# A change to a kernel

A Trainium2 kernel in raw Bass. Each change is traced through the code before it is run; then its result is given, and at the end why.

## The inputs

The reference program's inputs, by name, type and shape:

~~~text
x: float32 [8, 100, 256]
ctx_512: float32 [8, 361, 128]
L0_attn_Wk: float32 [256, 256]
L0_attn_bk: float32 [256]
L0_attn_Wv: float32 [256, 1024]
L0_attn_bv: float32 [1024]
L0_attn_Wf: float32 [1024, 256]
L0_attn_bf: float32 [256]
L0_xattn_Wq: float32 [256, 256]
L0_xattn_bq: float32 [256]
L0_xattn_Wk: float32 [128, 256]
L0_xattn_bk: float32 [256]
L0_xattn_Wv: float32 [128, 256]
L0_xattn_bv: float32 [256]
L0_ffn_W_shared: float32 [256, 256]
L0_ffn_b_shared: float32 [256]
L0_ffn_W_experts: float32 [8, 256, 256]
L0_ffn_b_experts: float32 [8, 256]
L0_ffn_W_router: float32 [8, 256]
L0_ffn_b_router: float32 [8]
L1_attn_w_qkv: float32 [768, 256]
L1_attn_w_proj: float32 [256, 256]
L1_attn_b_proj: float32 [256]
L1_xattn_Wq: float32 [256, 256]
L1_xattn_bq: float32 [256]
L1_xattn_Wk: float32 [128, 256]
L1_xattn_bk: float32 [256]
L1_xattn_Wv: float32 [128, 256]
L1_xattn_bv: float32 [256]
L1_xattn_Wo: float32 [256, 256]
L1_xattn_bo: float32 [256]
L1_ffn_centroids: float32 [8, 256]
L1_ffn_routing_bias: float32 [8]
L1_ffn_Wfc_r: float32 [8, 1024, 256]
L1_ffn_Wproj_r: float32 [8, 256, 1024]
L1_ffn_Wfc_sh: float32 [2, 1024, 256]
L1_ffn_Wproj_sh: float32 [2, 256, 1024]
L2_attn_w_qkv: float32 [256, 768]
L2_attn_b_qkv: float32 [768]
L2_attn_w_proj: float32 [256, 256]
L2_attn_b_proj: float32 [256]
L2_xattn_Wq: float32 [256, 1024]
L2_xattn_Wk: float32 [128, 1024]
L2_xattn_Wv: float32 [128, 1024]
L2_xattn_Wo: float32 [1024, 256]
L2_xattn_bo: float32 [256]
L2_ffn_w1_w: float32 [1024, 256]
L2_ffn_w1_s: float32 [1024]
L2_ffn_w2_w: float32 [1024, 256]
L2_ffn_w2_s: float32 [1024]
L2_ffn_h1_w: float32 [1024, 1024]
L2_ffn_h1_s: float32 [1024]
L2_ffn_h2_w: float32 [1024, 1024]
L2_ffn_h2_s: float32 [1024]
L2_ffn_w3_w: float32 [256, 1024]
L2_ffn_w3_s: float32 [256]
L3_attn_Wq: float32 [256, 256]
L3_attn_Wk: float32 [256, 64]
L3_attn_Wv: float32 [256, 64]
L3_attn_Wo: float32 [256, 256]
L3_xattn_Wq: float32 [256, 256]
L3_xattn_Wkv: float32 [512, 128]
L3_xattn_Wo: float32 [256, 256]
L3_ffn_gru_w_ih: float32 [3072, 256]
L3_ffn_gru_w_hh: float32 [3072, 1024]
L3_ffn_expr_w: float32 [1024, 256]
L3_ffn_ctx_w: float32 [1024, 256]
L3_ffn_ctx_b: float32 [1024]
L3_ffn_gate_w: float32 [8, 512, 256]
L3_ffn_up_w: float32 [8, 512, 256]
L3_ffn_down_w: float32 [8, 256, 512]
L3_ffn_shared_gate_w: float32 [512, 256]
L3_ffn_shared_up_w: float32 [512, 256]
L3_ffn_shared_down_w: float32 [256, 512]
~~~

## The kernel

This version passes the check below. Parts that the changes do not touch are left out, as marked.

~~~python
from contextlib import ExitStack, contextmanager
import numpy as np
import concourse.bass as bass
from concourse import mybir
F32 = mybir.dt.float32
I32 = mybir.dt.int32
ACT = mybir.ActivationFunctionType
ALU = mybir.AluOpType
AX = mybir.AxisListType.X
B, S, D, E = 8, 100, 256, 8
T = B * S
P = 128
C = D // P
NK, KR, KC = 361, 121, 3
NKP = KR * KC
CTX = 128
H = 16
HD = D // H
F1, E1 = 1024, 10
F2 = 1024
# ... lines 21 to 26 stand in the diff
def packing(*items):
# ... lines 28 to 34 left out
WA, WA_N = packing(
# ... lines 36 to 53 left out
AT_FW2 = 27900
AT_PJ3 = 31996
AT_FW = 34300
AT_WORK2 = 38396
AT_W12 = 39304
# ... lines 59 to 70 left out
class Count:
    def __init__(self, eng, sems):
        self.eng, self.sems = eng, sems
        self.before, self.now = dict(d_evac=2, a_evac=2), {}
        self.lap, self.per, self.parity = None, {}, {"d": 0, "a": 0}
    def add(self, key, n=1):
        self.now[key] = self.now.get(key, 0) + n
        return self.now[key]
# ... lines 79 to 86 left out
    def wait(self, key, n):
        self.eng.wait_ge(self.sems[key], self.value(key, n))
# ... lines 89 to 102 left out
        self.now, self.lap, self.per = {}, None, {}
def build(nc, dram, out):
    with ExitStack() as ctx:
        def sb(name, shape):
            return ctx.enter_context(nc.sbuf_tensor(name, shape, F32))
        def scratch(name, shape):
            return nc.dram_tensor(name, shape, F32, kind="Internal").ap()
        X = sb("X", [S, B * D])
        XN = sb("XN", [S, B * D])
        XNT = sb("XNT", [P, C, T])
        const = sb("const_sb", [P, CONST_N])
        arena = sb("arena", [P, ARENA])
# ... lines 115 to 118 left out
        small = sb("small", [S, 16, B, E])
# ... lines 120 to 123 left out
        peaks2 = sb("peaks2", [S, 3, 4, 2])
# ... lines 125 to 132 stand in the diff
            at, n = pack[name]
# ... lines 134 to 140 left out
        ident, ones, ones8 = cst("ident"), cst("ones"), cst("ones8")[0:1, :]
# ... lines 142 to 153 left out
        def block_of(at_, *dims):
            n_ = int(np.prod(dims))
# ... lines 156 to 169 stand in the diff
        pair_y = block_of(AT_PAIRS + 3328, 2, D)
# ... lines 171 to 187 left out
        g0 = 30720
        def gru(n):
            nonlocal g0
            a = arena[:, g0:g0 + n]
            g0 += n
# ... lines 193 to 204 stand in the diff
        xw_out = gru(2 * 3072).rearrange("p (i n) -> p i n", i=2)
        cb = gru(1024)
# ... lines 207 to 222 stand in the diff
            if start is not None:
# ... lines 224 to 293 left out
        assert 7168 <= at - B * NKP and at <= AT_WC, at
        names = (
# ... lines 296 to 309 stand in the diff
        RING = {"d": 4, "a": 6}
        MARK = {}
# ... lines 312 to 318 left out
        def before(table, ph, i, own=0):
# ... lines 320 to 328 left out
        def columns_of(b, n=1):
# ... lines 330 to 341 left out
        EXACT = ((0, 121), (121, 241), (241, 361))
# ... lines 343 to 353 left out
        def _(pe):
# ... lines 355 to 362 left out
            def full(ring, last):
                last.then_inc(sem[ring + "_full"], 1)
                n.add(ring + "_full")
# ... lines 366 to 371 left out
            def tokens(ring, parts, cols, bias=None):
                u, k = open_unit(ring)
                for i, (a, b) in enumerate(parts):
                    last = nc.tensor.matmul(u[0:S, 0:cols], a, b, start=i == 0, stop=bias is None and i == len(parts) - 1)
                if bias is not None:
                    last = nc.tensor.matmul(u[0:S, 0:cols], ones[0:1, 0:S], bias, start=False, stop=True)
                full(ring, last)
                return k
            passed = {}
            def wait(name, value):
                if passed.get(name, 0) < value:
                    pe.wait_ge(sem[name], value)
                    passed[name] = value
# ... lines 385 to 743 left out
            def stream(ph):
                for i in range(-3, items_of(ph) + 2):
                    if i == (-1 if ph == "C" else -3):
                        wait("set_done", 1 + "ABC".index(ph))
                    now, then = kind_of(ph, i), kind_of(ph, i + 1)
                    past, later = kind_of(ph, i - 1), kind_of(ph, i + 2)
# ... lines 750 to 812 left out
            def all_features(ring, parts, half):
                u, k = open_unit(ring)
                for i, (w, x) in enumerate(parts):
                    last = nc.tensor.matmul(u[:, 0:HALF], w, x[:, half * HALF:(half + 1) * HALF],
# ... lines 817 to 825 stand in the diff
                    for kk in range(C):
                        last = nc.tensor.matmul(u[0:S, b * E:(b + 1) * E], XNT[:, kk, b * S:(b + 1) * S], w[:, kk, :],
                                                start=kk == 0, stop=kk == C - 1)
                full("d", last)
# ... lines 830 to 836 left out
            def sort_pairs(stage):
# ... lines 838 to 840 left out
                for b in range(B - 1):
                    later = u[0:S, (b + 1) * E:B * E].rearrange("p (b e) -> p b e", e=E)
# ... lines 843 to 880 left out
            pe.wait_ge(sem["l_shared"], 16)
# ... lines 882 to 885 left out
            pe.wait_ge(sem["l_shared"], 32)
# ... lines 887 to 923 left out
            pe.wait_ge(sem["l_w3"], 32)
            down(h0T, w3, 8)
            pe.wait_ge(sem["l_wc"], 16)
            pe.wait_ge(sem["l_ctxs"], 48)
# ... lines 928 to 942 stand in the diff
            pe.wait_ge(sem["l_cw"], 32)
            pe.wait_ge(sem["zeroed"], 1)
            u, k = open_unit("d")
            for j in range(4):
                for kk in range(C):
                    nc.tensor.matmul(u[32 * j:32 * j + 32, 0:256], mean[:, kk, :], cw[:, kk, 256 * j:256 * j + 256],
                                     start=kk == 0, stop=False, skip_group_check=True)
                last = nc.tensor.matmul(u[32 * j:32 * j + 32, 0:256], ones8, cb[0:1, 256 * j:256 * j + 256],
                                        start=False, stop=True, skip_group_check=True)
# ... lines 952 to 957 stand in the diff
                for ub in blocks:
                    for j in range(4):
                        last = nc.tensor.matmul(banks[32 * j:32 * j + 32, 2 * c + i, 0:384].rearrange("p (g n) -> p g n", g=3),
# ... lines 961 to 963 left out
            pe.wait_ge(sem["l_whh"], 16 * 32)
            with pe.Fori(0, S // 2) as t:
                for i in range(2):
                    pe.wait_ge(sem["h_turned"], 4 * t + 2 * i + 1)
                    gates(i, 0, (0, 1, 2, 3), opens=True)
                    gates(i, 1, (0, 1), opens=True)
                    pe.wait_ge(sem["h_turned"], 4 * t + 2 * i + 2)
# ... lines 971 to 984 stand in the diff
                    u, k = open_unit(ring)
# ... lines 986 to 1004 left out
            pe.wait_ge(sem["l_up%d" % shared_slot], load_of(1, shared_slot))
# ... lines 1006 to 1012 left out
            for t in range(PAIR_TILES + 1):
# ... lines 1014 to 1016 left out
                    ups.append(gated_up(t))
# ... lines 1018 to 1024 stand in the diff
            def take():
                n.next("a_full")
                bank = RING["a"] + n.parity["a"]
                n.parity["a"] ^= 1
                n.add("a_evac")
                return banks[:, bank, :]
            def evac(dst, rows, cols, func=ACT.Copy, scale=1.0):
                nc.scalar.activation(dst, like(dst, take()[0:rows, 0:cols]), func, scale=scale).then_inc(sem["a_evac"], 1)
# ... lines 1033 to 1036 left out
            def evacuate(dst, rows, cols, *key, func=ACT.Copy, bias=0.0, scale=1.0):
                u, evac_ = taken(*key)
                nc.scalar.activation(dst, u[0:rows, 0:cols], func, bias=bias, scale=scale).then_inc(sem[evac_], 1)
            def group_work(ph, i, r):
                qA = mem[ph].get("qA")
                for s, kind in enumerate(KINDS[ph]):
                    for g in range(2):
# ... lines 1044 to 1048 left out
                        if kind == "band" and (at_, r) == (0, 3):
                            u, evac_ = taken(ph, s, g, "v")
                            dst = vS[0:S, 4 * g:4 * g + 4, :].rearrange("p b (j e) -> p b j e", j=4)[:, :, :, 0:HD]
# ... lines 1052 to 1090 left out
            def keys_of(ph, i, c):
                if kind_of(ph, i) == "whole":
                    dst, bias = k1[:, i % 2, c, :], wa("x_bk")[:, c:c + 1]
# ... lines 1094 to 1203 left out
            def turned_all():
                for b in range(B):
                    evac(XNT[:, :, b * S:(b + 1) * S], P, 2 * S)
# ... lines 1207 to 1227 left out
            for f in range(8):
                for half in range(2):
                    if 2 * f + half >= 2:
                        n.wait("d_evac", gated + 2 * f + half - 1)
                    u = take()
                    nc.scalar.activation(silu2[:, half, :], u[:, 0:HALF], ACT.Silu, scale=s2[:, 0, f:f + 1]
                                         ).then_inc(sem["a_evac"], 1)
            for i in range(16):
                dst = h1T if i < 8 else h0T
                for half in range(2):
                    u = take()
                    nc.scalar.activation(dst[:, i % 8, half * HALF:(half + 1) * HALF], u[:, 0:HALF], ACT.Gelu,
# ... lines 1240 to 1253 stand in the diff
                    for c in range(2):
                        k = 2 * i + c + 1
                        us = slice(c * P, (c + 1) * P)
                        act.wait_ge(sem["pre"], 4 * t + k)
                        nc.scalar.activation(rz[:, c, :], pre[:, c, :], ACT.Sigmoid).then_inc(sem["rz_done"], 1)
# ... lines 1259 to 1270 stand in the diff
            gated = n.got("d_evac")
            def gated_features(i):
                u = take()
                if i >= 2:
                    n.wait("d_evac", gated + i - 1 + (1 if i >= 4 else 0))
                nc.scalar.activation(silu3[:, i % 2, :], u[:, 0:HALF], ACT.Silu).then_inc(sem["a_evac"], 1)
            for i in range(2):
                gated_features(i)
            n.wait("gate_d", n.add("gate_d"))
            nc.scalar.activation(small[:, 12, :, 0], small[:, 11, :, 0], ACT.Exp).then_inc(sem["gate_e"], 1)
# ... lines 1281 to 1286 left out
        def _(dve):
            n = Count(dve, sem)
            steps = [0]
            def step(ins):
                steps[0] += 1
                ins.then_inc(sem["v_step"], 1)
                dve.wait_ge(sem["v_step"], steps[0])
            def settle():
                step(nc.vector.memset(idle[:, 0:1], 0.0))
            signals = [1]
            def signal(key, by=1):
                signals[0] += 1
                nc.vector.memset(idle[:, signals[0]:signals[0] + 1], 0.0).then_inc(sem[key], by)
# ... lines 1300 to 1308 left out
            def take():
                n.next("d_full")
                bank = RING["d"] + n.parity["d"]
                n.parity["d"] ^= 1
                n.add("d_evac")
                return banks[:, bank, :]
            def emptied(last):
                last.then_inc(sem["d_evac"], 1)
# ... lines 1317 to 1320 left out
            def evac(dst, rows, cols):
                emptied(nc.vector.tensor_copy(dst, like(dst, take()[0:rows, 0:cols])))
# ... lines 1323 to 1583 left out
            nc.vector.memset(stats[:, :, :], 0.0).then_inc(sem["d_evac"], 2)
            nc.vector.memset(small[:, :, :, :], 0.0).then_inc(sem["a_evac"], 2)
            nc.vector.memset(banks[:, 6:8, 4 * S:416], 0.0).then_inc(sem["psum_set"], 1)
            settle()
            dve.wait_ge(sem["l_x"], 16)
# ... lines 1589 to 1609 left out
            def phase_over():
                signal("phase")
# ... lines 1612 to 1644 left out
            def shared_rows(then=None):
                for b in range(B):
                    xs = X[:, b * D:(b + 1) * D]
                    emptied(nc.vector.tensor_tensor(xs, xs, take()[0:S, 0:D], ALU.add))
                    if then is not None:
                        own()
                        then(b)
                own()
            def pair_tiles(stage):
                def turned(t):
                    dve.wait_ge(sem["xt_full"], stage * PAIR_TILES + t + 1)
                    nc.vector.tensor_copy(pair_xT[:, t % 2].rearrange("p k t -> p (k t)"), banks[:, t % 2, 0:D]).then_inc(sem["xt_evac"], 1)
                turned(0)
                for t in range(PAIR_TILES + 1):
# ... lines 1659 to 1664 left out
                    if t >= 1:
                        k = t - 1
                        u = take()
                        if k >= 2:
# ... lines 1669 to 1675 stand in the diff
                        for b in range(2 * g, 2 * g + 2):
# ... lines 1677 to 1682 stand in the diff
            sort_tables()
            dve.wait_ge(sem["l_rb"], 32)
            u = take()
# ... lines 1686 to 1688 left out
            n.wait("d_evac", n.got("d_evac"))
# ... lines 1690 to 1712 left out
            dve.wait_ge(sem["l_w3"], 32)
# ... lines 1714 to 1721 left out
            phase_over()
            norm_all()
# ... lines 1724 to 1737 stand in the diff
                    own()
                    step(nc.vector.memset(xin[:, :, :, :], 0.0))
# ... lines 1740 to 1796 stand in the diff
            step(nc.vector.tensor_scalar(t(2), dots[:, 0], 1e-12, None, ALU.max))
            step(nc.vector.reciprocal(t(3), t(2)))
            step(nc.vector.tensor_tensor(t(4), dots[:, 0], t(3), ALU.mult))
            step(nc.vector.tensor_scalar(t(4), t(4), 1e-8, None, ALU.max))
            step(nc.vector.tensor_scalar(t(5), dots[:, 1], 1e-8, None, ALU.max))
            step(nc.vector.tensor_tensor(t(4), t(4), t(5), ALU.mult))
            step(nc.vector.reciprocal(t(5), t(4)))
# ... lines 1804 to 1829 stand in the diff
                n.next("a_evac")
                emptied(nc.vector.tensor_tensor(h3[:, i // 2, i % 2 * HALF:i % 2 * HALF + HALF], take()[:, 0:HALF], silu3[:, i % 2, :], ALU.mult))
# ... lines 1832 to 1834 left out
            shares(B)
# ... lines 1836 to 1843 stand in the diff
            def step(ins):
                steps[0] += 1
                ins.then_inc(sem["g_step"], 1)
                pool.wait_ge(sem["g_step"], steps[0])
# ... lines 1848 to 1929 left out
        def _(sp):
            def load(dst, name, s, n=16):
                sp.dma_start(dst, dram[name]).then_inc(sem[s], n)
# ... lines 1933 to 1937 left out
            def row_of(name):
                at_, n_ = WA[name]
# ... lines 1940 to 1960 left out
            for b in range(B):
                _, _, evac_, value = unit_of(("A", "pv", 3 * B + b))
                sp.wait_ge(sem[evac_], value)
                sp.dma_start(turned_rows[b], XNT[:, :, columns_of(b)]).then_inc(sem["o_turn"], 16)
# ... lines 1965 to 1969 left out
            fcs = dram["fc"].rearrange("(e p) n -> e p n", e=E1)
# ... lines 1971 to 1979 stand in the diff
            sp.dma_start(arena[:, 0:WB_USED], dram["WB"][:, 0:WB_USED]).then_inc(sem["l_wb"], 16)
# ... lines 1981 to 1984 left out
            sp.dma_start(mem["B"]["ctx"], ctx_rows).then_inc(sem["l_ctxs"], 16)
            sp.wait_ge(sem["l_wb"], 48)
            sp.dma_start(arena[16:17, WB["wo"][0]:WB["wo"][0] + D], bias_of("r_bo")).then_inc(sem["l_wb"], 16)
            def expert_of(t):
                return sp.value_load(tiles_i[0:1, t:t + 1], min_val=0, max_val=E - 1)
            def load_up(stage, t):
                if t == 1 and stage == 0:
                    sp.wait_ge(sem["a_full"], MARK["shared1_up"])
                if t == shared_slot and stage == 1:
                    sp.wait_ge(sem["d_full"], MARK["shared3_up"])
# ... lines 1995 to 2001 stand in the diff
                    sp.wait_ge(sem["d_full"], MARK["shared1_down"])
# ... lines 2003 to 2009 stand in the diff
                    sp.wait_ge(sem["xt_full"], stage * PAIR_TILES + t - 2)
# ... lines 2011 to 2031 left out
            gus = dram["gu"].rearrange("(e p) n -> e p n", e=E3)
            dns = dram["dn"].rearrange("(e p) n -> e p n", e=E3)
# ... lines 2034 to 2043 left out
                sp.dma_start(mem["C"]["ctx"], ctx_rows).then_inc(sem["l_ctxs"], 16)
# ... lines 2045 to 2056 left out
            for i in range(16):
                if i >= 4:
                    sp.wait_ge(sem["a_evac"], MARK["slots"][i - 4])
# ... lines 2060 to 2062 left out
            sp.wait_ge(sem["phase"], 4)
            load(arena[:, 24576:30720], "wih", "l_gru")
# ... lines 2065 to 2113 stand in the diff
                sp.dma_start(out[4 * g:4 * g + 4].rearrange("b s d -> s b d"), X[:, 4 * g * D:4 * g * D + 4 * D].rearrange("s (b d) -> s b d", b=4)
# ... lines 2115 to 2151 left out
def layouts(a):
# ... lines 2153 to 2177 left out
    each = lambda m: np.repeat(m.reshape(D, 4, HD), 4, axis=1).reshape(D, D)
# ... lines 2179 to 2195 left out
    return dict(
        const=pack(CONST, CONST_N, constants()), x=a["x"], ctxT=context.reshape(B * CTX, NKP),
        WA=pack(WA, WA_N, wa), WB=pack(WB, WB_N, wb), WC=pack(WC, WC_N, wc),
# ... lines 2199 to 2205 left out
        ew=rows_first(t("expr_w").T), gu=np.concatenate(gate_up, 0),
        dn=stack(list(t("down_w")) + [t("shared_down_w")]))
def kernel(**inputs):
# ... lines 2209 to 2212 left out
    dram = {name: nc.dram_tensor(name, m.shape, F32, kind="ExternalInput").ap() for name, m in arrays.items()}
# ... lines 2214 to 2216 left out
~~~

## The check

Each version is built for the chip and then run in the instruction-level simulator with its race detector on. The run must end, and the outputs must be finite and agree with the reference within bounds. A version can fail by a data race, a semaphore race, a deadlock, NaN or inf, wrong values, a read of memory that it has not written, or a refusal by the build. The simulator fills memory that was never written with NaN and refuses most reads of bytes that still belong to an earlier tile.

## Change 1, to the kernel above

~~~diff
--- before.py
+++ after.py
@@ -21,6 +21,9 @@
 F3, E3 = 512, 9
 G, ED = 1024, 128
 HALF = T // 2
+LAP = 10
+LAPS = S // LAP
+ROWS = LAP * B
 TILES = -(-T // P)
 EPS = 1e-5
 MASKED = -1e30
@@ -125,8 +128,10 @@
         rbias = sb("rbias", [S, E])
         banks = ctx.enter_context(nc.psum_tensor("banks", [P, 8, 512], F32))
         turned = scratch("turned", (B, D * S))
-        history = scratch("history", (B, S, G))
-        xw = scratch("xw", (T, 3 * G))
+        history = scratch("history", (S, B, G))
+        xw = scratch("xw", ((S + 2) * B, 3 * G))
+        shown = scratch("shown", (T, G))
+        score_rows = scratch("score_rows", (T, E))
         pair_rows = scratch("pair_rows", (PAIR_TILES * P, D))
         pair_outs = scratch("pair_outs", (PAIR_TILES * P, D))
         def cut(pack, base, name, *dims):
@@ -156,14 +161,15 @@
             names_ = "abc"[:len(dims)]
             a = arena[:, at_:at_ + n_]
             return a if len(dims) == 1 else a.rearrange("p (%s) -> p %s" % (" ".join(names_), " ".join(names_)), **dict(zip(names_[:-1], dims)))
-        up_at = (AT_W12, AT_FW, AT_FW2)
-        down_at = (AT_W12 + 2048, AT_FW + 2048, AT_PJ3)
-        up_w = [block_of(a_, 2, 1024) for a_ in up_at]
-        gate_up_w = [block_of(a_, 2, 2, 512) for a_ in up_at]
-        held_down = block_of(AT_PJ3 + 1024, 4, D)
+        up_at = ((AT_W12, AT_FW, AT_FW2), (0, 3072, 6144))
+        down_at = ((AT_W12 + 2048, AT_FW + 2048, AT_PJ3), (2048, 5120, 8192))
+        held_at = 9216
+        up_w = [block_of(a_, 2, 1024) for a_ in up_at[0]]
+        gate_up_w = [block_of(a_, 2, 2, 512) for a_ in up_at[1]]
+        held_down = block_of(held_at, 4, D)
         shared_slot = PAIR_TILES % 3
-        small_down_w = [block_of(a_, 4, D) for a_ in down_at]
-        down_w = [block_of(a_, 8, D) for a_ in down_at]
+        down_w = [block_of(a_, 8, D) for a_ in down_at[0]]
+        small_down_w = [block_of(a_, 4, D) for a_ in down_at[1]]
         pair_x = block_of(AT_PAIRS, 3, D)
         pair_xT = block_of(AT_PAIRS + 768, 2, C, P)
         pair_h = block_of(AT_PAIRS + 1280, 2, 8, P)
@@ -193,12 +199,15 @@
             return a
         h = gru(512).rearrange("p (i n) -> p i n", i=2)
         hT = gru(512).rearrange("p (i n) -> p i n", i=2)
+        pre_at = g0
         pre = gru(512).rearrange("p (c n) -> p c n", c=2)
         rz = gru(512).rearrange("p (c n) -> p c n", c=2)
         omz = gru(256)
         zh = gru(256)
         cand = gru(256)
         t1 = gru(256)
+        pre_on = arena[:, pre_at:g0]
+        assert g0 - pre_at == 2048
         mean = gru(64).rearrange("p (k q) -> p k q", k=2)
         warm = gru(8)
         xin = gru(2 * 768).rearrange("p (i g n) -> p i g n", i=2, g=3)
@@ -207,16 +216,17 @@
         assert g0 <= ARENA, g0
         cw = xw_out[:, 1, 0:2048].rearrange("p (k g) -> p k g", k=2)
         wih_flat = arena[:, 24576:30720].rearrange("p (k n) -> p k n", k=2)
-        ew = arena[:, 0:2048].rearrange("p (k g) -> p k g", k=2)
-        R = arena[0:S, 2048:2048 + 2 * G].rearrange("p (i g) -> p i g", i=2)
-        ex = arena[0:S, 4096:4096 + G]
-        prod = arena[0:S, 5120:5120 + G]
-        dots = arena[0:S, 6144:6144 + 3 * B * E].rearrange("p (q b e) -> p q b e", q=3, b=B)
-        gram = arena[0:S, 6400:6400 + 512].rearrange("p (b q) -> p b q", b=B)
-        gsq = arena[0:S, 6912:6912 + 512].rearrange("p (b q) -> p b q", b=B)
-        pen = arena[0:S, 7424:7424 + 16]
-        h3 = arena[:, 8192:8192 + 3200].rearrange("p (f t) -> p f t", f=4)
-        silu3 = arena[:, 12288:12288 + 800].rearrange("p (r t) -> p r t", r=2)
+        ew = pre_on.rearrange("p (k g) -> p k g", k=2)
+        seen = arena[0:ROWS, 24576:25600]
+        expr = arena[0:ROWS, 25600:26624]
+        prod = arena[0:ROWS, 26624:28672].rearrange("p (i g) -> p i g", i=2)
+        gram = arena[0:ROWS, 28672:29312].rearrange("p (c q) -> p c q", c=LAPS)
+        gsq = arena[0:ROWS, 29312:29952].rearrange("p (c q) -> p c q", c=LAPS)
+        dots = arena[0:ROWS, 29952:30192].rearrange("p (q c e) -> p q c e", q=3, c=LAPS)
+        pen = arena[0:S, 30192:30208]
+        tabs = arena[0:ROWS, 14300:15260].rearrange("p (i c e) -> p i c e", i=12, c=LAPS)
+        h3 = arena[:, 10240:13440].rearrange("p (f t) -> p f t", f=4)
+        silu3 = arena[:, 13440:14240].rearrange("p (r t) -> p r t", r=2)
         at = 0
         def room(n, start=None):
             nonlocal at
@@ -296,14 +306,14 @@
             "d_full", "d_evac", "a_full", "a_evac",
             "xn", "root_in", "root_out", "gate_d", "gate_e", "turn0", "turn1", "v_step", "a_step", "silu", "phase", "raw",
             "gates0", "gates1", "pre", "rz_done", "n_in", "n_done", "h_new", "h_turned", "xw0", "xw1", "l_x0", "l_x1", "l_whh",
-            "pen_in", "R_used", "zeroed",
+            "pen_in", "seen_used", "expr_used", "scored", "zeroed",
             "m_full0", "m_full1", "m_evac0", "m_evac1", "sc_full", "sc_free", "t_full", "t_masked", "t_free", "t_free_d", "ln", "known", "rotated", "set_open", "set_done", "y_set", "psum_set", "g_step", "peaks", "scaled", "divided", "gelu", "gates_ready", "doubled",
             "l_ctxs", "l_wo", "l_wa0", "l_small",
             "picked", "placed", "tiles_known", "zero_set", "xt_full", "xt_evac", "y_ready",
             "l_zero", "l_sorted", "l_held", "l_up0", "l_up1", "l_up2", "l_down0", "l_down1", "l_down2", "l_shared",
             "l_px0", "l_px1", "l_px2", "l_py0", "l_py1", "l_back0", "l_back1", "l_back2", "l_back3",
             "l_const", "l_x", "l_wa", "l_wb", "l_wc", "l_rb", "l_w2", "l_s0", "l_s1",
-            "l_s2", "l_s3", "l_w3", "l_gru", "l_cw", "l_h0", "l_h1", "l_gu", "l_dn", "l_ew", "l_R0", "l_R1",
+            "l_s2", "l_s3", "l_w3", "l_gru", "l_cw", "l_h0", "l_h1", "l_gu", "l_dn", "l_ew", "l_seen", "l_expr", "l_pad", "l_score",
             "o_turn", "l_out")
         sem = {name: ctx.enter_context(nc.semaphore(name)) for name in names}
         block = ctx.enter_context(nc.Block())
@@ -817,9 +827,9 @@
                                             start=i == 0, stop=i == len(parts) - 1)
                 full(ring, last)
                 return k
-            def down(hid, w, chunks):
+            def down(hid, w, chunks, of=columns_of):
                 for b in range(B):
-                    tokens("d", [(hid[:, f, b * S:(b + 1) * S], w[:, f, :]) for f in range(chunks)], D)
+                    tokens("d", [(hid[:, f, of(b)], w[:, f, :]) for f in range(chunks)], D)
             def router_rows(w):
                 u, _ = open_unit("d")
                 for b in range(B):
@@ -928,15 +938,16 @@
             pe.wait_ge(sem["l_wo"], 16 * 24)
             stream("C")
             turn_all()
-            def input_gates(i):
+            def token_products(i, w, units):
                 rows = min(P, T - i * P)
-                for q in range(6):
+                for q in range(units):
                     ring = "ad"[q % 2]
                     u, k = open_unit(ring)
                     for kk in range(C):
-                        last = nc.tensor.matmul(u[0:rows, :], XNT[:, kk, i * P:i * P + rows], wih_flat[:, kk, 512 * q:512 * q + 512],
-                                                start=kk == 0, stop=kk == C - 1)
+                        last = nc.tensor.matmul(u[0:rows, :], XNT[:, kk, i * P:i * P + rows], w[:, kk, 512 * q:512 * q + 512], start=kk == 0, stop=kk == C - 1)
                     full(ring, last)
+            def input_gates(i):
+                token_products(i, wih_flat, 6)
             MARK["xw"] = {key: n.value(key, n.got(key)) for key in ("d_evac", "a_evac")}
             pe.wait_ge(sem["l_gru"], 16)
             input_gates(0)
@@ -952,6 +963,9 @@
             full("d", last)
             for i in range(1, TILES):
                 input_gates(i)
+            pe.wait_ge(sem["l_ew"], 16)
+            for i in range(TILES):
+                token_products(i, ew, 2)
             evacuated("a")
             evacuated("d")
             def gates(i, c, blocks, opens=False):
@@ -971,14 +985,9 @@
                     gates(i, 0, (4, 5, 6, 7)).then_inc(sem["gates0"], 1)
                     gates(i, 1, (2, 3))
                     gates(i, 1, (4, 5, 6, 7)).then_inc(sem["gates1"], 1)
-            pe.wait_ge(sem["l_ew"], 16)
-            pe.wait_ge(sem["h_turned"], 2 * S + 2)
-            for b in range(B):
-                for j in range(2):
-                    tokens("a", [(XNT[:, kk, b * S:(b + 1) * S], ew[:, kk, 512 * j:512 * j + 512]) for kk in range(C)], 512)
             pe.wait_ge(sem["pen_in"], 1)
             u, k = open_unit("d")
-            full("d", nc.tensor.matmul(u[0:S, 0:1], ones[0:S, 0:S], pen[:, 8:9], start=True, stop=True))
+            full("d", nc.tensor.matmul(u[0:ROWS, 0:1], ones[0:ROWS, 0:ROWS], pen[0:ROWS, 8:9], start=True, stop=True))
             def gated_up(t):
                 pairs_ready(1, t)
                 for u_, ring in enumerate("ad"):
@@ -1018,7 +1027,7 @@
                 if t >= 1:
                     gated_down(t - 1, ups[t - 1])
             pe.wait_ge(sem["l_held"], 16)
-            down(h3, held_down, 4)
+            down(h3, held_down, 4, of=lambda b: slice(b, T, B))
         @block.scalar
         def _(act):
             n = Count(act, sem)
@@ -1240,14 +1249,15 @@
                                          scale=s2[:, 2 + i // 8, i % 8:i % 8 + 1]).then_inc(sem["a_evac"], 1)
             n.add("d_evac", 16 + 8)
             stream("C")
-            turned_all()
-            for i in range(TILES):
-                rows = min(P, T - i * P)
-                for q in (0, 2, 4):
-                    if i >= 2 and q == 0:
-                        act.wait_ge(sem["xw%d" % (i % 2)], 16 * (i // 2))
+            for b in range(B):
+                evac(XNT[:, :, b:T:B], P, 2 * S)
+            for i in range(2 * TILES):
+                rows = min(P, T - i % TILES * P)
+                if i >= 2:
+                    act.wait_ge(sem["xw%d" % (i % 2)], 16 * (i // 2))
+                for q in (0, 2, 4) if i < TILES else (0,):
                     evac(xw_out[0:rows, i % 2, 512 * q:512 * q + 512], rows, 512)
-            n.add("d_evac", 1 + 3 * TILES)
+            n.add("d_evac", 1 + 4 * TILES)
             nc.scalar.preload_act_table(ACT.Sigmoid)
             with act.Fori(0, S // 2) as t:
                 for i in range(2):
@@ -1259,12 +1269,7 @@
                         nc.scalar.activation(omz[:, us], pre[:, c, P:2 * P], ACT.Sigmoid, scale=-1.0)
                         act.wait_ge(sem["n_in"], 4 * t + k)
                         nc.scalar.activation(cand[:, us], t1[:, us], ACT.Tanh).then_inc(sem["n_done"], 1)
-            for b in range(B):
-                if b:
-                    act.wait_ge(sem["R_used"], b)
-                for j in range(2):
-                    evac(ex[:, 512 * j:512 * j + 512], S, 512)
-            for i, norms in enumerate((dots[:, 0:2], small[:, 7])):
+            for i, norms in enumerate((dots[:, 0:2], tabs[:, 7])):
                 act.wait_ge(sem["root_in"], i + 1)
                 nc.scalar.activation(norms, norms, ACT.Sqrt).then_inc(sem["root_out"], 1)
             n.add("d_evac")
@@ -1669,7 +1674,7 @@
                             dve.wait_ge(sem["l_py%d" % (k % 2)], rows_of(stage, k - 2, 2))
                         emptied(nc.vector.tensor_copy(pair_y[:, k % 2], u[:, 0:D]))
                         signal("y_ready")
-            def pairs_back(stage):
+            def pairs_back(stage, then=lambda g: None):
                 for g in range(4):
                     dve.wait_ge(sem["l_back%d" % g], 64 * stage + 64)
                     for k in range(2):
@@ -1677,6 +1682,7 @@
                             xs = X[:, b * D:(b + 1) * D]
                             last = nc.vector.scalar_tensor_tensor(xs, pair_back[:, b, k, :], small[:, 5 + 2 * k, b, 0:1], xs, ALU.mult, ALU.add)
                         step(last)
+                    then(g)
             phase_over()
             norm_all()
             step(nc.vector.tensor_tensor(X[:, :], X[:, :], XN[:, :], ALU.add))
@@ -1724,14 +1730,14 @@
             step(nc.vector.memset(mean[:, :, :], 0.0))
             n.wait("a_evac", n.got("a_evac"))
             for kk in range(C):
-                last = nc.vector.tensor_reduce(mean[:, kk, 0:B], XNT[:, kk, :].rearrange("p (b s) -> p b s", b=B), AX, ALU.add)
+                last = nc.vector.tensor_reduce(mean[:, kk, 0:B], XNT[:, kk, :].rearrange("p (s b) -> p b s", b=B), AX, ALU.add)
             step(last)
             nc.vector.tensor_scalar(mean[:, :, :], mean[:, :, :], 1.0 / S, None, ALU.mult).then_inc(sem["zeroed"], 1)
-            for i in range(TILES):
-                rows = min(P, T - i * P)
-                for q in (1, 3, 5):
-                    if i >= 2 and q == 1:
-                        dve.wait_ge(sem["xw%d" % (i % 2)], 16 * (i // 2))
+            for i in range(2 * TILES):
+                rows = min(P, T - i % TILES * P)
+                if i >= 2:
+                    dve.wait_ge(sem["xw%d" % (i % 2)], 16 * (i // 2))
+                for q in (1, 3, 5) if i < TILES else (1,):
                     evac(xw_out[0:rows, i % 2, 512 * q:512 * q + 512], rows, 512)
                 if i == 0:
                     emptied(nc.vector.tensor_copy(h[:, 1, :], take()[:, 0:256]))
@@ -1740,57 +1746,84 @@
                     signal("h_new", 2)
                     for j in range(2):
                         signal("l_h%d" % j, 64)
-            n.add("a_evac", 3 * TILES)
+            n.add("a_evac", 4 * TILES)
             for c in range(2):
                 nc.vector.transpose(hT[:, 1, c * P:(c + 1) * P], h[:, 1, c * P:(c + 1) * P]).then_inc(sem["h_turned"], 1)
             dve.sem_clear(sem["v_step"])
             steps[0] = 0
-            with dve.Fori(0, S // 2) as t:
-                for i in range(2):
-                    for c in range(2):
-                        k = 2 * i + c + 1
-                        us = slice(c * P, (c + 1) * P)
-                        hn = banks[:, 2 * c + i, 2 * P:3 * P]
-                        dve.wait_ge(sem["gates%d" % c], 2 * t + i + 1)
-                        if c == 0:
-                            dve.wait_ge(sem["l_x%d" % i], 64 * t + 64)
-                        nc.vector.tensor_tensor(pre[:, c, :].rearrange("p (g n) -> p g n", g=2),
-                                                banks[:, 2 * c + i, 0:2 * P].rearrange("p (g n) -> p g n", g=2),
-                                                xin[:, i, 0:2, us], ALU.add).then_inc(sem["pre"], 1)
-                        dve.wait_ge(sem["rz_done"], 4 * t + k)
-                        step(nc.vector.tensor_tensor(t1[:, us], rz[:, c, 0:P], hn, ALU.mult))
-                        nc.vector.tensor_tensor(t1[:, us], t1[:, us], xin[:, i, 2, us], ALU.add).then_inc(sem["n_in"], 1)
-                        step(nc.vector.tensor_tensor(zh[:, us], rz[:, c, P:2 * P], h[:, 1 - i, us], ALU.mult))
-                        dve.wait_ge(sem["n_done"], 4 * t + k)
-                        step(nc.vector.tensor_tensor(cand[:, us], cand[:, us], omz[:, us], ALU.mult))
-                        if c == 0:
-                            dve.wait_ge(sem["l_h%d" % i], 64 * t + 64)
-                        nc.vector.tensor_tensor(h[:, i, us], cand[:, us], zh[:, us], ALU.add).then_inc(sem["h_new"], 1)
-                        dve.wait_ge(sem["h_new"], 4 * t + k + 2)
-                        nc.vector.transpose(hT[:, i, us], h[:, i, us]).then_inc(sem["h_turned"], 1)
+            def step_of(i, at_):
+                for c in range(2):
+                    k = 2 * i + c + 1
+                    us = slice(c * P, (c + 1) * P)
+                    hn = banks[:, 2 * c + i, 2 * P:3 * P]
+                    dve.wait_ge(sem["gates%d" % c], at_(2, i + 1))
+                    if c == 0:
+                        dve.wait_ge(sem["l_x%d" % i], at_(64, 64))
+                    nc.vector.tensor_tensor(pre[:, c, :].rearrange("p (g n) -> p g n", g=2),
+                                            banks[:, 2 * c + i, 0:2 * P].rearrange("p (g n) -> p g n", g=2),
+                                            xin[:, i, 0:2, us], ALU.add).then_inc(sem["pre"], 1)
+                    dve.wait_ge(sem["rz_done"], at_(4, k))
+                    step(nc.vector.tensor_tensor(t1[:, us], rz[:, c, 0:P], hn, ALU.mult))
+                    nc.vector.tensor_tensor(t1[:, us], t1[:, us], xin[:, i, 2, us], ALU.add).then_inc(sem["n_in"], 1)
+                    step(nc.vector.tensor_tensor(zh[:, us], rz[:, c, P:2 * P], h[:, 1 - i, us], ALU.mult))
+                    dve.wait_ge(sem["n_done"], at_(4, k))
+                    step(nc.vector.tensor_tensor(cand[:, us], cand[:, us], omz[:, us], ALU.mult))
+                    if c == 0:
+                        dve.wait_ge(sem["l_h%d" % i], at_(64, 64))
+                    nc.vector.tensor_tensor(h[:, i, us], cand[:, us], zh[:, us], ALU.add).then_inc(sem["h_new"], 1)
+                    dve.wait_ge(sem["h_new"], at_(4, k + 2))
+                    nc.vector.transpose(hT[:, i, us], h[:, i, us]).then_inc(sem["h_turned"], 1)
+            def settled():
                 settle()
                 dve.sem_clear(sem["v_step"])
                 steps[0] = 0
             eight = lambda a: a.rearrange("p (e d) -> p e d", d=ED)
-            dve.wait_ge(sem["h_turned"], 2 * S + 2)
+            def dots_of(k, chunk):
+                into = prod[:, k % 2, :]
+                if k < 3:
+                    x, y = ((expr, expr), (expr, seen), (seen, seen))[k]
+                    last = nc.vector.tensor_tensor(into, x, y, ALU.mult)
+                    if k == 1:
+                        last.then_inc(sem["expr_used"], 1)
+                        settle()
+                    else:
+                        step(last)
+                    dst = dots[:, (1, 2, 0)[k], chunk, :]
+                    m = E
+                else:
+                    s_ = k - 2
+                    m = E - s_
+                    step(nc.vector.tensor_tensor(into[:, 0:m * ED], seen[:, 0:m * ED], seen[:, s_ * ED:], ALU.mult))
+                    dst = gram[:, chunk, s_:s_ + (m - 1) * (E + 1) + 1:E + 1]
+                last = nc.vector.tensor_reduce(dst, into[:, 0:m * ED].rearrange("p (o e d) -> p o e d", o=1, d=ED), AX, ALU.add)
+                if k == 9:
+                    last.then_inc(sem["seen_used"], 1)
+            signal("seen_used")
+            with dve.Fori(0, LAP // 2) as t:
+                for i in range(2):
+                    step_of(i, lambda a, b_: a * t + b_)
+                settled()
+            with dve.Fori(1, LAPS) as lap:
+                for k in range(LAP):
+                    step_of(k % 2, lambda a, b_: (a * LAP // 2) * lap + (a * (k // 2) + b_))
+                    if k == 0:
+                        dve.wait_ge(sem["l_expr"], 16 * lap)
+                    if k == 1:
+                        dve.wait_ge(sem["l_seen"], 16 * lap)
+                    dots_of(k, bass.ds(lap - 1, 1))
+                settled()
+            dve.wait_ge(sem["l_expr"], 16 * LAPS)
+            dve.wait_ge(sem["l_seen"], 16 * LAPS)
+            for k in range(LAP):
+                dots_of(k, slice(LAPS - 1, LAPS))
             sort_tables()
-            for b in range(B):
-                dve.wait_ge(sem["l_R%d" % (b % 2)], 16 * (b // 2 + 1))
-                rb = R[:, b % 2, :]
-                step(nc.vector.tensor_tensor(prod, rb, rb, ALU.mult))
-                step(nc.vector.tensor_reduce(dots[:, 0, b, :], eight(prod), AX, ALU.add))
-                for s_ in range(1, E):
-                    m = E - s_
-                    step(nc.vector.tensor_tensor(prod[:, 0:m * ED], rb[:, 0:m * ED], rb[:, s_ * ED:], ALU.mult))
-                    step(nc.vector.tensor_reduce(gram[:, b, s_:s_ + (m - 1) * (E + 1) + 1:E + 1], eight(prod[:, 0:m * ED]), AX, ALU.add))
-                    step(nc.vector.tensor_copy(gram[:, b, E * s_:E * s_ + (m - 1) * (E + 1) + 1:E + 1], gram[:, b, s_:s_ + (m - 1) * (E + 1) + 1:E + 1]))
-                n.wait("a_evac", n.add("a_evac", 2))
-                step(nc.vector.tensor_tensor(prod, ex, ex, ALU.mult))
-                step(nc.vector.tensor_reduce(dots[:, 1, b, :], eight(prod), AX, ALU.add))
-                nc.vector.tensor_tensor(prod, ex, rb, ALU.mult).then_inc(sem["R_used"], 1)
-                dve.wait_ge(sem["R_used"], b + 1)
-                step(nc.vector.tensor_reduce(dots[:, 2, b, :], eight(prod), AX, ALU.add))
-            t = lambda i: small[:, i]
+            dve.wait_ge(sem["seen_used"], LAPS + 1)
+            for s_ in range(1, E):
+                m = E - s_
+                last = nc.vector.tensor_copy(gram[:, :, E * s_:E * s_ + (m - 1) * (E + 1) + 1:E + 1],
+                                             gram[:, :, s_:s_ + (m - 1) * (E + 1) + 1:E + 1])
+            step(last)
+            t = lambda i: tabs[:, i]
             step(nc.vector.tensor_copy(gram[:, :, 0:E * E:E + 1], dots[:, 0]))
             signal("root_in")
             dve.wait_ge(sem["root_out"], 1)
@@ -1804,26 +1837,26 @@
             step(nc.vector.tensor_tensor(t(6), dots[:, 2], t(3), ALU.mult))
             step(nc.vector.tensor_tensor(t(6), t(6), t(5), ALU.mult))
             step(nc.vector.tensor_scalar(t(6), t(6), -1.0, 1.0, ALU.mult, ALU.add))
-            for b in range(B):
-                gb = gram[:, b, :].rearrange("p (e f) -> p e f", e=E)
-                step(nc.vector.tensor_tensor(gb, gb, t(3)[:, b, :].unsqueeze(2).to_broadcast([S, E, E]), ALU.mult))
-                step(nc.vector.tensor_tensor(gb, gb, t(3)[:, b, :].unsqueeze(1).to_broadcast([S, E, E]), ALU.mult))
+            g4 = gram.rearrange("p c (e f) -> p c e f", e=E)
+            step(nc.vector.tensor_tensor(g4, g4, t(3).unsqueeze(3).to_broadcast([ROWS, LAPS, E, E]), ALU.mult))
+            step(nc.vector.tensor_tensor(g4, g4, t(3).unsqueeze(2).to_broadcast([ROWS, LAPS, E, E]), ALU.mult))
             step(nc.vector.tensor_scalar(gram[:, :, 0:E * E:E + 1], gram[:, :, 0:E * E:E + 1], -1.0, None, ALU.add))
             step(nc.vector.tensor_tensor(gsq, gram, gram, ALU.mult))
-            g3 = gsq.rearrange("p b (e f) -> p (b e) f", e=E)
-            t7 = t(7).rearrange("p b e -> p (b e)")
+            g3 = gsq.rearrange("p c (e f) -> p (c e) f", e=E)
+            t7 = t(7).rearrange("p c e -> p (c e)")
             nc.vector.tensor_reduce(t7, g3, AX, ALU.add).then_inc(sem["root_in"], 1)
             dve.wait_ge(sem["root_out"], 2)
             step(nc.vector.tensor_scalar(t(7), t(7), 1e-12, None, ALU.max))
             step(nc.vector.reciprocal(t(7), t(7)))
-            gr = gram.rearrange("p b (e f) -> p (b e) f", e=E)
-            step(nc.vector.tensor_tensor(gr, gr, t7.unsqueeze(2).to_broadcast([S, B * E, E]), ALU.mult))
+            gr = gram.rearrange("p c (e f) -> p (c e) f", e=E)
+            step(nc.vector.tensor_tensor(gr, gr, t7.unsqueeze(2).to_broadcast([ROWS, LAPS * E, E]), ALU.mult))
             step(nc.vector.tensor_tensor(gsq, gram, gram, ALU.mult))
-            nc.vector.tensor_reduce(pen[:, 8:9], gsq.rearrange("p b q -> p (b q)"), AX, ALU.add).then_inc(sem["pen_in"], 1)
-            emptied(nc.vector.tensor_scalar(pen[:, 9:10], take()[0:S, 0:1], 1.0 / T, 1.0, ALU.mult, ALU.add))
+            nc.vector.tensor_reduce(pen[0:ROWS, 8:9], gsq.rearrange("p c q -> p (c q)"), AX, ALU.add).then_inc(sem["pen_in"], 1)
+            emptied(nc.vector.tensor_scalar(pen[0:ROWS, 9:10], take()[0:ROWS, 0:1], 1.0 / T, 1.0, ALU.mult, ALU.add))
             own()
-            step(nc.vector.tensor_scalar(t(0), t(6), pen[:, 9:10], None, ALU.mult))
-            step(nc.vector.tensor_copy(t(1), t(0)))
+            nc.vector.tensor_scalar(t(0), t(6), pen[0:ROWS, 9:10], None, ALU.mult).then_inc(sem["scored"], 1)
+            dve.wait_ge(sem["l_score"], 32)
+            step(nc.vector.tensor_copy(small[:, 1], small[:, 0]))
             pick_two(B, small[:, 0], small[:, 1])
             pairs_chosen()
             def gated_features(i):
@@ -1836,8 +1869,8 @@
             for i in range(2, 8):
                 gated_features(i)
             pair_tiles(1)
-            pairs_back(1)
-            shared_rows(lambda b: phase_over() if b % 4 == 3 else None)
+            shared_rows()
+            pairs_back(1, lambda g: phase_over() if g % 2 else None)
         @block.gpsimd
         def _(pool):
             steps = [0]
@@ -1971,9 +2004,9 @@
             pjs = dram["pj"].rearrange("(e p) n -> e p n", e=E1)
             words = lambda at_, n_: arena[:, at_:at_ + n_]
             sp.wait_ge(sem["phase"], 1)
-            sp.dma_start(words(up_at[1], 2048), fcs[E]).then_inc(sem["l_shared"], 16)
+            sp.dma_start(words(up_at[0][1], 2048), fcs[E]).then_inc(sem["l_shared"], 16)
             sp.wait_ge(sem["l_shared"], 16)
-            sp.dma_start(words(down_at[1], 2048), pjs[E]).then_inc(sem["l_shared"], 16)
+            sp.dma_start(words(down_at[0][1], 2048), pjs[E]).then_inc(sem["l_shared"], 16)
             sp.wait_ge(sem["zero_set"], 1)
             sp.dma_start(pair_rows.rearrange("(t p) d -> p t d", p=P), pair_y[:, 0].unsqueeze(1).to_broadcast([P, PAIR_TILES, D])
                          ).then_inc(sem["l_zero"], 16)
@@ -1995,7 +2028,7 @@
                 if t >= 3:
                     sp.wait_ge(sem["da"[stage == 0] + "_full"], MARK["up%d" % stage][t - 3])
                 experts = (fcs, gus)[stage]
-                sp.dma_start(words(up_at[t % 3], 2048), experts[bass.ds(expert_of(t), 1)].rearrange("o p n -> (o p) n")
+                sp.dma_start(words(up_at[stage][t % 3], 2048), experts[bass.ds(expert_of(t), 1)].rearrange("o p n -> (o p) n")
                              if t < PAIR_TILES else experts[E + 1]).then_inc(sem["l_up%d" % (t % 3)], 16)
             def load_down(stage, t):
                 if t == 1 and stage == 0:
@@ -2003,7 +2036,7 @@
                 if t >= 3:
                     sp.wait_ge(sem["d_full"], MARK["down%d" % stage][t - 3])
                 experts, n_ = ((pjs, 2048), (dns, 1024))[stage]
-                sp.dma_start(words(down_at[t % 3], n_), experts[bass.ds(expert_of(t), 1)].rearrange("o p n -> (o p) n")
+                sp.dma_start(words(down_at[stage][t % 3], n_), experts[bass.ds(expert_of(t), 1)].rearrange("o p n -> (o p) n")
                              if t < PAIR_TILES else experts[E + 1]).then_inc(sem["l_down%d" % (t % 3)], 16)
             def load_rows(stage, t):
                 if t >= 3:
@@ -2065,49 +2098,74 @@
             load(xw_out[:, 1, 0:2048], "ctx_w", "l_cw")
             load(cb[0:1, :], "ctx_b", "l_cw")
             whh_rows = dram["whh"].rearrange("(v q) (j c n) -> v q j c n", v=4, c=2, n=3072)
-            for j in range(4):
-                for c in range(2):
-                    for v in range(4):
-                        ub = 4 * c + v
-                        sp.dma_start(arena[32 * j:32 * j + 32, 3072 * ub:3072 * ub + 3072], whh_rows[v, :, j, c, :]
-                                     ).then_inc(sem["l_whh"], 16)
-            for i in range(TILES):
-                rows = min(P, T - i * P)
-                sp.wait_ge(sem["a_evac"], MARK["xw"]["a_evac"] + 3 * i + 3)
-                sp.wait_ge(sem["d_evac"], MARK["xw"]["d_evac"] + 3 * i + 3 + (i > 0))
-                sp.dma_start(xw[i * P:i * P + rows, :], xw_out[0:rows, i % 2, :]).then_inc(sem["xw%d" % (i % 2)], 16)
-            sp.wait_ge(sem["xw0"], 16 * 4)
-            sp.wait_ge(sem["xw1"], 16 * 3)
-            by_group = history.rearrange("b s (j u) -> s j b u", j=4)
-            x_rows = xw.rearrange("(b s) (j g u) -> s j b g u", b=B, j=4, g=3)
+            parts = [(j, c, v) for j in range(4) for c in range(2) for v in range(4)]
+            def load_whh(some):
+                for j, c, v in some:
+                    ub = 4 * c + v
+                    sp.dma_start(arena[32 * j:32 * j + 32, 3072 * ub:3072 * ub + 3072], whh_rows[v, :, j, c, :]).then_inc(sem["l_whh"], 16)
+            by_group = history.rearrange("s b (j u) -> s j b u", j=4)
+            x_rows = xw.rearrange("(s b) (j g u) -> s j b g u", b=B, j=4, g=3)
+            def load_x(row, i):
+                for j in range(4):
+                    src_ = x_rows[bass.ds(row, 1), j].rearrange("o b g u -> (o b) g u")
+                    sp.dma_start(xin[32 * j:32 * j + B, i], src_).then_inc(sem["l_x%d" % i], 16)
+            def store_h(row, i):
+                for j in range(4):
+                    sp.dma_start(by_group[bass.ds(row, 1), j].rearrange("o b u -> (o b) u"), h[32 * j:32 * j + B, i, :]
+                                 ).then_inc(sem["l_h%d" % i], 16)
+            seen_rows = history.rearrange("(c s) b g -> c (s b) g", s=LAP)
+            expr_rows = shown.rearrange("(c p) g -> c p g", p=ROWS)
+            load_whh(parts[0:8])
+            for i in range(2 * TILES):
+                rows = min(P, T - i % TILES * P)
+                later = i - TILES + 1
+                sp.wait_ge(sem["a_evac"], MARK["xw"]["a_evac"] + (3 * i + 3 if later <= 0 else 3 * TILES + later))
+                sp.wait_ge(sem["d_evac"], MARK["xw"]["d_evac"] + (3 * i + 3 if later <= 0 else 3 * TILES + later) + (i > 0))
+                if later <= 0:
+                    sp.dma_start(xw[i * P:i * P + rows, :], xw_out[0:rows, i % 2, :]).then_inc(sem["xw%d" % (i % 2)], 16)
+                    load_whh(parts[8 + 4 * i:12 + 4 * i])
+                else:
+                    at_ = (i - TILES) * P
+                    sp.dma_start(shown[at_:at_ + rows, :], xw_out[0:rows, i % 2, 0:G]).then_inc(sem["xw%d" % (i % 2)], 16)
+                if i == 0:
+                    load(pre_on, "ew", "l_ew")
+                if i == 3:
+                    for k in range(2):
+                        load_x(k, k)
+            sp.dma_start(xw[T:T + 2 * B, :], xw_out[0:2 * B, 0, :]).then_inc(sem["l_pad"], 16)
+            sp.wait_ge(sem["l_pad"], 16)
+            sp.wait_ge(sem["xw0"], 16 * TILES)
+            sp.wait_ge(sem["xw1"], 16 * TILES)
+            sp.dma_start(expr, expr_rows[0]).then_inc(sem["l_expr"], 16)
+            def transfers_of(row, i, at_):
+                sp.wait_ge(sem["n_in"], at_(4, 2 * i + 2))
+                load_x(row + 2, i)
+                sp.wait_ge(sem["h_new"], at_(4, 2 * i + 4))
+                store_h(row, i)
+            with sp.Fori(0, LAP // 2) as t:
+                for i in range(2):
+                    transfers_of(2 * t + i, i, lambda a, b_: a * t + b_)
+            with sp.Fori(1, LAPS) as lap:
+                for i in range(2):
+                    sp.wait_ge(sem["l_h%d" % i], 64 * LAP // 2 * lap + 64)
+                sp.wait_ge(sem["seen_used"], lap)
+                sp.dma_start(seen, seen_rows[bass.ds(lap - 1, 1)].rearrange("o p g -> (o p) g")).then_inc(sem["l_seen"], 16)
+                for k in range(LAP):
+                    transfers_of(LAP * lap + k, k % 2, lambda a, b_: (a * LAP // 2) * lap + (a * (k // 2) + b_))
+                    if k == LAP // 2:
+                        sp.wait_ge(sem["expr_used"], lap)
+                        sp.dma_start(expr, expr_rows[bass.ds(lap, 1)].rearrange("o p g -> (o p) g")).then_inc(sem["l_expr"], 16)
             for i in range(2):
-                for j in range(4):
-                    sp.dma_start(xin[32 * j:32 * j + B, i], x_rows[i, j]).then_inc(sem["l_x%d" % i], 16)
-            with sp.Fori(0, S // 2 - 1) as t:
-                for i in range(2):
-                    sp.wait_ge(sem["n_in"], 4 * t + 2 * i + 2)
-                    for j in range(4):
-                        sp.dma_start(xin[32 * j:32 * j + B, i], x_rows[bass.ds(2 * t + 2 + i, 1), j].rearrange("o b g u -> (o b) g u")
-                                     ).then_inc(sem["l_x%d" % i], 16)
-                    sp.wait_ge(sem["h_new"], 4 * t + 2 * i + 4)
-                    for j in range(4):
-                        sp.dma_start(by_group[bass.ds(2 * t + i, 1), j].rearrange("o b u -> (o b) u"), h[32 * j:32 * j + B, i, :]
-                                     ).then_inc(sem["l_h%d" % i], 16)
-            for i in range(2):
-                sp.wait_ge(sem["h_new"], 2 * S - 2 + 2 * i + 2)
-                for j in range(4):
-                    sp.dma_start(by_group[S - 2 + i, j], h[32 * j:32 * j + B, i, :]).then_inc(sem["l_h%d" % i], 16)
+                sp.wait_ge(sem["l_h%d" % i], 64 * (S // 2 + 1))
+            sp.wait_ge(sem["seen_used"], LAPS)
+            sp.dma_start(seen, seen_rows[LAPS - 1]).then_inc(sem["l_seen"], 16)
             sp.wait_ge(sem["h_turned"], 2 * S + 2)
-            load(arena[:, 0:2048], "ew", "l_ew")
-            sp.wait_ge(sem["l_h0"], 64 * (S // 2 + 1))
-            sp.wait_ge(sem["l_h1"], 64 * (S // 2 + 1))
-            for b in range(B):
-                if b >= 2:
-                    sp.wait_ge(sem["R_used"], b - 1)
-                sp.dma_start(R[:, b % 2, :], history[b]).then_inc(sem["l_R%d" % (b % 2)], 16)
-                if b == 1:
-                    sp.dma_start(words(up_at[shared_slot], 2048), gus[E]).then_inc(sem["l_up%d" % shared_slot], 16)
-                    sp.dma_start(words(AT_PJ3 + 1024, 1024), dns[E]).then_inc(sem["l_held"], 16)
+            sp.dma_start(words(up_at[1][shared_slot], 2048), gus[E]).then_inc(sem["l_up%d" % shared_slot], 16)
+            sp.dma_start(words(held_at, 1024), dns[E]).then_inc(sem["l_held"], 16)
+            sp.wait_ge(sem["scored"], 1)
+            sp.dma_start(score_rows.rearrange("(c p) e -> p c e", p=ROWS), tabs[:, 0]).then_inc(sem["l_score"], 16)
+            sp.wait_ge(sem["l_score"], 16)
+            sp.dma_start(small[:, 0], score_rows.rearrange("(s b) e -> s b e", b=B)).then_inc(sem["l_score"], 16)
             tile_transfers(1, PAIR_TILES - 1)
             for g in range(2):
                 sp.wait_ge(sem["phase"], 5 + g)
~~~

### Trace

1. The diff, in order.
 - Constants: `LAP = 10`, `LAPS = 10`, `ROWS = 80`.
 - DRAM: `history` becomes (S, B, G), `xw` gains 2*B rows, `shown` and `score_rows` are new.
 - Expert weights: `up_at`, `down_at` become pairs, one tuple per stage; `held_at = 9216`; `up_w`, `gate_up_w`, `down_w`, `small_down_w` are rebuilt.
 - Arena: `pre_on`, `ew`, `seen`, `expr`, `prod`, `gram`, `gsq`, `dots`, `tabs`, `h3`, `silu3` move.
 - Semaphores: `seen_used`, `expr_used`, `scored`, `l_seen`, `l_expr`, `l_pad`, `l_score`.
 - PE: `down(of=)`, `token_products`, expert products before the recurrence.
 - ACT: XNT in (s b) order, evacuation loop of 2*TILES trips.
 - DVE: `step_of`, `dots_of`, lap loops, penalties on 80 rows, `shared_rows` before `pairs_back`.
 - SP: `load_whh` in pieces, lap transfers, per-stage weight addresses, score round trip.

2. Do the evacuation counts agree? T = 800, TILES = 7. `token_products` opens 6 units for a gate tile (three "a", three "d") and 2 for an expert tile. ACT takes 3*7 + 7 = 28, matching `n.add("a_evac", 4 * TILES)`. DVE takes 28 plus one for `h`, matching `1 + 4 * TILES`. SP at i = 7 has `later` = 1 and waits a_evac 21+1, d_evac 21+1+1. Slot reuse at i = 2 waits xw0 >= 16; at i = 13, xw1 >= 96, which is six stores. The closing `16 * TILES` = 112 is seven stores on each. Closed.

3. Are all weight pieces of the recurrence loaded? `parts` has 32 entries: 8 at first, then four each for i = 0..5; i = 6 slices an empty list. PE waits `16 * 32`. `ew` lands in `pre_on` (31744..33792) at i = 0, after the first tile is evacuated, and `pre` is first written after `gates0`, which PE increments behind its `ew` products. The Trainium skill states that matmuls start and complete in program order. Closed.

4. Is `xin` loaded before `xw` is stored? `load_x(k, k)` runs at i = 3, after a_evac covers tile 3; ACT reached tile 3 only past `xw0 >= 16`. The DVE memset of `xin` precedes its tile-1 copies, which SP has also waited for. Closed.

5. The laps. `(a * LAP // 2) * lap + a * (k // 2) + b_` is a*t + b_ with t = 5*lap + k//2. At lap 1, SP waits l_h >= 320 + 64: the preset 64 plus five stores of 64. `seen_used` is preset to 1, so chunk 0 is loaded; DVE waits l_seen 16 at k = 1 and raises seen_used at k = 9. Lap 9 ends with seen_used 10; the last chunk makes l_seen 160, and the final pass makes seen_used 11 = `LAPS + 1`. `expr` is loaded once ahead and once per lap after `expr_used`, giving l_expr 160. No cycle appears: the expr reload sits after k = 5 and waits for work done at k = 1. The last `load_x` reads rows 100 and 101, which `l_pad` filled. Closed.

6. Are the table operands legal? E = 8. `gram` is 10*64 words, `dots` 3*10*8, `tabs` 12*80. Upper-diagonal slices end at 56 for s_ = 1 with m = 7. `to_broadcast([ROWS, LAPS, E, E])` leaves three free dimensions; the Trainium skill's page on DVE scalar operands gives `tensor_tensor` three 3-D patterns, and its SBUF page keeps partitions apart from the steps. The penalty matmul sums 80 partitions. `scored`, then l_score 16 and 32, order the round trip, with row c*80 + p = s*8 + b. Closed. The added `signal("seen_used")` takes one more column of `idle`, whose width is left out.

7. Do token orders agree downstream? XNT is (s b); `mean` reduces "p (s b) -> p b s"; `h3` inherits that order and `down(..., of=lambda b: slice(b, T, B))` picks one batch. `shared_rows` before `pairs_back` matches the d-ring order, since `pairs_back` takes no unit. The `phase_over` at g = 1 and 3 covers batches 0..3 and 4..7. Closed.

8. Do expert reads and loads use the same addresses? Stage 1 loads `words(up_at[stage][t % 3], 2048)`, so words 0, 3072 or 6144. The shared expert goes to `up_at[1][shared_slot]`. Downs go to `down_at[1]`, read through `small_down_w`, built from `down_at[1]`: they match. The gated views are `gate_up_w = [block_of(a_, 2, 2, 512) for a_ in up_at[0]]`, so 39304, 34300 and 27900. Their shape, 2*2*512 with F3 = 512, is that of `gus`, while `up_w` (2, 1024) is that of `fcs`. The body of `gated_up` is left out, but the view's shape and name fit only the second stage. Nothing after the first stage loads an expert at those addresses.

9. What stands there? 27900..29948 holds `prod`, `gram` and `gsq` in partitions 0..79, and old `wih` above. 34300..36348 holds `xin` and `xw_out` slot 0. 39304..41352 holds `xw_out` slot 1. All these bytes were written with finite values, so neither NaN nor an unwritten read follows. The gated experts then multiply tokens by gate tables and product leftovers, and both the routed and shared second-stage outputs are wrong on every schedule.

10. Could that read also be a race? The last `load_x` (rows 100 and 101) writes `xin` at 33864..35400 and no engine waits for its l_x: DVE's largest wait is 64*50. PE's read of 34300.. at t = 1 is therefore not ordered with it by a wait on l_x. The load is issued in the last lap, long before, so an actual overlap is unlikely; a strict detector could still report it.

11. Weighing. The waits, counts and layouts close. The fault is `gate_up_w` over `up_at[0]` while stage 1 fills `up_at[1]`: stale finite weights on every schedule, hence wrong values. Second in rank is the `xin` load without a wait on its l_x under the same stale view, possible as a race report. The forecast is a failure by wrong values.

Verdict before the run: it gives wrong values (chance of passing: 4 in 100).

### Result

The version failed with a semaphore race.

~~~text
SemaphoreRace: The program ends on core 0 but no engine of the core is ordered after these semaphore increments. Wait for each on core 0 before the program ends (a plain Pool drain also waits for Pool's own DMAs):
  semaphore $126 l_x0: SP (I-17586) (incremented it to 3216), SP (I-17591) (incremented it to 3232), SP (I-17596) (incremented it to 3248), SP (I-17601) (incremented it to 3264)
  semaphore $127 l_x1: SP (I-17632) (incremented it to 3216), SP (I-17637) (incremented it to 3232), SP (I-17642) (incremented it to 3248), SP (I-17647) (incremented it to 3264)
~~~

## Trying a fix

Step 10 found these loads: the last `load_x` calls, for rows 100 and 101, raise l_x0 and l_x1 from 3200 to 3264, past DVE's largest wait of 64*50 = 3200. A wait for 64*51 on each is missing. Step 8 misquotes `gate_up_w`, which already takes `up_at[1]`.

~~~diff
--- before.py
+++ after.py
@@ -2158,4 +2158,5 @@
             for i in range(2):
                 sp.wait_ge(sem["l_h%d" % i], 64 * (S // 2 + 1))
+                sp.wait_ge(sem["l_x%d" % i], 64 * (S // 2 + 1))
             sp.wait_ge(sem["seen_used"], LAPS)
             sp.dma_start(seen, seen_rows[LAPS - 1]).then_inc(sem["l_seen"], 16)
~~~

Each slot of `xin` is loaded once ahead and 50 times in the laps, four DMAs of 16 each: 51*64 = 3264, the message's last value. SP waits after its last issue and the loads need nothing further, so no cycle arises. The remaining risk is a second fault that this message hid: `AT_PAIRS` and several bodies are left out, so an overlap with the new addresses cannot be excluded. A pass is more likely than not. Chance of passing: 85 in 100.

The patched version passed the check.

The run confirms that waiting for the full count on both semaphores clears the message and that no second fault was hidden in the checked run; the patched version was not run on a chip. The patch cures the fault. The same wait could stand later on SP, or the last lap could skip the padding loads.

## Why change 1 failed

The rule, that some engine must be ordered after every DMA's semaphore increment before the program ends, comes from the message. Before the change, `sp.Fori(0, S // 2 - 1)` stopped the prefetch one trip early, so DVE's last wait covered every load. Harm on a chip is unclear: the recurrence uses none of the padding, and much work follows these loads (not run).

The trace in hindsight. Step 10 had the fact, "no engine waits for its l_x: DVE's largest wait is 64*50", but asked only whether PE's read could race with the load. Step 5 closed the same load on "rows 100 and 101, which `l_pad` filled", which settles its source and not its completion. Setting the final total of each semaphore against its largest wait, with the removed `S // 2 - 1` beside it, would have shown the fault.

Steps 8, 9 and 11 forecast wrong values from `gate_up_w` over `up_at[0]`. That misquotes the diff, which prints `gate_up_w = [block_of(a_, 2, 2, 512) for a_ in up_at[1]]`, the addresses that stage 1 fills. The patched version leaves that line alone and met the bounds. Step 10's possible conflict of PE's read with `xin` falls with it: at t = 1 the view starts at word 3072, not 34300. Step 11's "The waits, counts and layouts close" is false for `l_x0` and `l_x1`.

To carry over. When a prefetch loop loses its special last trip and loads padding instead, compare each DMA semaphore's final total with the largest wait on it: the message shows this checker rejects DMA increments that nothing is ordered after, even for data that is never used.
